# A change to a kernel

A Trainium2 kernel in raw Bass. Each change is traced through the code before it is run; then its result is given, and at the end why.

## The inputs

From the reference program:

~~~python
kernel_name = 'mk_vit_tower_d2_tok_img1024_r4_a0db8c'
~~~

The reference program's inputs, by name, type and shape:

~~~text
x: float32 [16, 3, 96, 96]
L0_tok_W_lin: float32 [256, 768]
L0_tok_b_lin: float32 [256]
L0_tok_class_token: float32 [1, 1, 256]
L0_tok_position_embeddings: float32 [1, 37, 256]
L0_attn_norm1_w: float32 [256]
L0_attn_norm2_w: float32 [256]
L0_attn_g_wq: float32 [256, 256]
L0_attn_g_kv_down: float32 [256, 64]
L0_attn_g_k_up: float32 [64, 64]
L0_attn_g_v_up: float32 [64, 64]
L0_attn_g_wo: float32 [256, 256]
L0_attn_l_wq: float32 [256, 256]
L0_attn_l_wk: float32 [256, 64]
L0_attn_l_wv: float32 [256, 64]
L0_attn_l_wo: float32 [256, 256]
L0_ffn_gate_w: float32 [32, 256]
L0_ffn_gate_bias: float32 [32]
L0_ffn_expert_gate: float32 [32, 128, 256]
L0_ffn_expert_up: float32 [32, 128, 256]
L0_ffn_expert_down: float32 [32, 256, 128]
L0_ffn_shared_gate: float32 [256, 256]
L0_ffn_shared_up: float32 [256, 256]
L0_ffn_shared_down: float32 [256, 256]
L1_attn_qkv_w: float32 [768, 256]
L1_attn_qkv_b: float32 [768]
L1_attn_out_w: float32 [256, 256]
L1_attn_out_b: float32 [256]
L1_ffn_w1: float32 [1024, 256]
L1_ffn_b1: float32 [1024]
L1_ffn_w2: float32 [256, 1024]
L1_ffn_b2: float32 [256]
~~~

## The kernel

This version passes the check below. Parts that the changes do not touch are left out, as marked.

~~~python
from contextlib import ExitStack
import concourse.bass as bass
from concourse import mybir
B = 16
PATCH, GRID = 16, 6
S = GRID * GRID + 1
T = B * S
D = 256
P = 128
C = D // P
KT = 3 * PATCH * PATCH // P
HEADS, KVH, HD = 16, 4, 16
LAT = 64
HALF = T // 2
HB = B // 2
PAIRS = B // 2
EP = 64
ROWS = 64 + S
TP = 640
HALFPOS = HEADS // 2
G4 = HEADS // KVH
VP = 2 * HD
EC = HEADS * S
EXPERTS, TOPK, GROUPS, PER_GROUP = 32, 8, 4, 8
SHARED = 2
UNITS = EXPERTS + SHARED
INNER = 128
EW = 3 * D
TT = 5
FF = 1024
FC = FF // P
DVE_CHUNKS, ACT_CHUNKS, POOL_CHUNKS = (4, 5), 4, (6, 7)
ROUTED_SCALING = 2.5
LN_EPS, RMS_EPS = 1e-5, 1e-6
START_BUSY = 16
BUSY = ((7, (0, 4, 14)), (0, (5, 0, 10)), (3, (5, 0, 8)), (7, (6, 4, 14)), (3, (5, 4, 10)))
LEAD = 3
QK_UNITS = ((0, 0), (1, 0), (2, 0), (2, 1), (0, 1), (1, 1))
ACT_VARIANTS = 2
WPIECES, VPIECES = 8, 8
WPIECE, VPIECE = C * FF // WPIECES, PAIRS * HEADS * 2 * (HD + 1) // VPIECES
VZ = 1 + VPIECES + 2
QP, MIN_RANGE = 127.0, 1e-6
ROUND = 1.5 * 2.0 ** 23
CONST_COLS, VEC_COLS = {}, {}
def _columns(table, widths):
    at = 0
    for name, width in widths:
        table[name] = (at, at + width)
        at += width
    return at
NCONST = _columns(CONST_COLS, [
# ... lines 53 to 55 left out
NVEC = _columns(VEC_COLS, [
    ("pos", C * S), ("base", C * S), ("norm1", C), ("norm2", C), ("qkv_b", 6), ("out_b", C),
    ("b1", FC), ("b2", C), ("gate_bias", EXPERTS)])
NBF = P + S
def program(nc, x, w_lin, consts, consts_bf, vecs, g_wq, g_down, g_k, g_v, g_wo, l_wq, l_wk, l_wv, l_wo,
            gate_w, experts, qkv_w, out_w, w1, w2, weights, out):
    f32, f32r, bf16 = mybir.dt.float32, mybir.dt.float32r, mybir.dt.bfloat16
    ALU, ACT, AX = mybir.AluOpType, mybir.ActivationFunctionType, mybir.AxisListType
    with ExitStack() as ctx:
        def sb(name, shape, dt=f32):
            return ctx.enter_context(nc.sbuf_tensor(name, shape, dt))
        def sem(name):
            return ctx.enter_context(nc.semaphore(name))
# ... lines 69 to 82 left out
        OT = G4 * PAIRS * S
# ... lines 84 to 87 left out
        w1_sb = sb("w1_sb", [P, C * FF])
        w2_sb = sb("w2_sb", [P, FC * D])
# ... lines 90 to 93 left out
        xc = sb("xc", [P, C, T])
        sq = sb("sq", [P, C, T])
        x0 = sb("x0", [P, C, T])
        xn = sb("xn", [P, C, TP])
        ars = sb("ars", [P, T])
        ars0 = sb("ars0", [P, T])
        var = sb("var", [P, T])
        nt = sb("nt", [P, T])
# ... lines 102 to 104 left out
        PAIRCOLS = C * 4 * 2 * S
# ... lines 106 to 120 left out
        on = sb("on", [P, 2, 2, P])
# ... lines 122 to 142 left out
        NRING = 4
# ... lines 144 to 156 left out
        pk = sb("pk", [P, 4])
# ... lines 158 to 163 left out
        eps = sb("eps", [P, 4])
        spare = sb("spare", [P, 16])
        rc = sb("rc", [P, G4 * S])
        psum = ctx.enter_context(nc.psum_tensor("psum", [P, 8, 512], f32))
        ps = [psum[:, i, :] for i in range(8)]
        def const(name, rows=P):
            a, b = CONST_COLS[name]
            return cst[0:rows, a:b]
        def vector(name):
            a, b = VEC_COLS[name]
            return vec[:, a:b]
        ident_bf = cstb[:, 0:P]
        causal_bf = cstb[:, P:P + S]
        def half(hf):
            return slice(hf * HALF, (hf + 1) * HALF)
        def image(b):
            return slice(b * S, (b + 1) * S)
# ... lines 181 to 183 left out
        s_wo_w = sem("output_weights_loaded")
        s_ffw = sem("ffn_weights_loaded")
        s_moe_w = sem("router_and_last_attention_weights_loaded")
        s_ring = [sem(f"expert_loaded{i}") for i in range(NRING)]
        s_init = sem("buffers_initialised")
        s_vz = sem("zeros_and_ones_beside_the_values_ready")
        s_zero = sem("zeros_for_warming_up")
        s_tok = sem("embedding_summed")
        s_h = sem("stream_ready")
        s_mean = sem("mean_summed")
        s_cent = sem("tokens_centred")
        s_sq = sem("squares_ready")
        s_var = sem("variance_summed")
        s_ars = sem("table_rsqrt_ready")
        s_xw = sem("tokens_weighted")
        s_xn = sem("normalised_ready")
        s_x0 = sem("attention_stream_ready")
        s_lat = sem("latent_summed")
        s_latv = sem("latent_copied")
        s_proj = sem("qk_projected")
        s_qcp = sem("qk_copied")
        s_swap = sem("qk_rows_exchanged")
        s_rope = sem("rope_products_ready")
        s_rsum = sem("rope_summed")
        s_rscaled = sem("rope_scaled")
        s_qsq = sem("qk_squares_ready")
        s_qms = sem("qk_mean_square_summed")
        s_qars = sem("qk_table_rsqrt_ready")
        s_qk = sem("qk_ready")
# ... lines 213 to 252 left out
        s_pk = sem("peaks_ready")
# ... lines 254 to 273 left out
        s_pool_own = sem("pool_step")
        block = ctx.enter_context(nc.Block())
        NPROJ = 3 * 2
        def cent_count(n, hf):
            return 2 * {0: 0, 2: 1, 3: 2, 4: 3}[n] + hf + 1
        def score_bank(a, p):
            return 4 + 2 * (p % 2) if a < 2 else 6
        def head_at(hd):
            return hd // 4 % 2 * HALFPOS + hd // 8 * 4 + hd % 4
        def variants(engine, dst, src, p, c):
            shape = [P, 4, 2 * S]
            return engine.tensor_tensor(dst[:, p % 2, c, :, :],
                                        src[:, c, 2 * p * S:2 * (p + 1) * S].unsqueeze(1).broadcast_to(shape),
                                        const("onehot4").unsqueeze(2).broadcast_to(shape), ALU.mult)
        def store_weights(engine, q):
            engine.dma_start(weights.rearrange("e (t q k) -> e t q k", t=TT, q=4)[:, :, q, :], wtr[32 * q:32 * q + 32, :, :])\
                .then_inc(s_wout, 16)
        @block.sync
        def _(sp):
# ... lines 293 to 297 left out
            sp.dma_start(lv_sb[:], l_wv).then_inc(s_attn_w[1], 16)
            sp.dma_start(w1_sb[:], w1).then_inc(s_ffw, 16)
            sp.dma_start(w2_sb[:], w2).then_inc(s_ffw, 16)
            sp.wait_ge(s_tok, 2)
            sp.dma_start(wo_sb, g_wo).then_inc(s_wo_w, 16)
# ... lines 303 to 310 left out
            def load_expert(u, expert):
                i = u % NRING
                sp.wait_ge(s_wsh, u + 1 - NRING)
                sp.wait_ge(s_wsl, u + 1 - NRING)
                sp.dma_start(ring[i], expert).then_inc(s_ring[i], 16)
            def spread_weights(i, row):
                sp.dma_start(wb[:, i, :], row.broadcast_to([P, T])).then_inc(s_wb[i], 16)
            for u in range(NRING, 2 * NRING):
                load_expert(u, experts[u, :, :])
# ... lines 320 to 340 left out
            for hf in range(2):
                sp.wait_ge(s_fin, 2 * hf + 1)
                sp.dma_start(out[:, 0, half(hf)], x0[:, 0, half(hf)]).then_inc(s_out, 16)
            sp.wait_ge(s_out, 64)
        @block.gpsimd
        def _(pool):
            nc.gpsimd.memset(eps[:, 0:1], LN_EPS).then_inc(s_init, 1)
            nc.gpsimd.memset(eps[:, 1:2], RMS_EPS * LN_EPS / (1.0 + RMS_EPS)).then_inc(s_init, 1)
            nc.gpsimd.memset(eps[:, 2:3], RMS_EPS).then_inc(s_init, 1)
            nc.gpsimd.memset(xn[:, :, T:TP], 0.0).then_inc(s_init, 1)
            nc.gpsimd.memset(latent[:, T:TP], 0.0).then_inc(s_init, 1)
            nc.gpsimd.memset(qt[:, :, T:TP], 0.0).then_inc(s_init, 1)
            nc.gpsimd.memset(e[:, :, EC:], 1.0).then_inc(s_init, 1)
            def norm_weighted(n, weight):
                src = x0 if n == 1 else xc
                for hf in range(2):
                    if n == 1:
                        pool.wait_ge(s_x0, 2 + hf + 1)
                    else:
                        pool.wait_ge(s_cent, cent_count(n, hf))
                    for c in range(C):
                        ins = nc.gpsimd.tensor_scalar(xn[:, c, half(hf)], src[:, c, half(hf)],
                                                      weight[:, c:c + 1], 0.0, ALU.mult, ALU.add)
                    ins.then_inc(s_xw, 1)
            def rope_sums(a):
                for u in range(NPROJ):
                    n = a * NPROJ + u
                    pool.wait_ge(s_rope, n + 1)
                    if n >= 2:
                        pool.wait_ge(s_qk, n - 1)
                    nc.gpsimd.tensor_tensor(rt[:, u % 2, :], ra[:, u % 2, :], rb[:, u % 2, :], ALU.add)\
                        .then_inc(s_rsum, 1)
                    pool.wait_ge(s_rsum, n + 1)
                    pool.wait_ge(s_qars, n + 1)
                    nc.gpsimd.tensor_tensor(rt[:, u % 2, :], rt[:, u % 2, :], rs[:, u % 2, :], ALU.mult)\
                        .then_inc(s_rscaled, 1)
            pool.wait_ge(s_tok, 2)
            nc.gpsimd.memset(region[:, OT:OT + V4], 0.0).then_inc(s_vz, 1)
            norm_weighted(0, vector("norm1"))
            rope_sums(0)
            norm_weighted(1, vector("norm2"))
            rope_sums(1)
            def low_part(u, i):
                pool.wait_ge(s_wsh, u + 1)
                nc.gpsimd.tensor_tensor(wl[i], ring[i], wh[i].bitcast(f32), ALU.subtract)\
                    .then_inc(s_wsl, 1)
            def activation_low_part(n, j):
                pool.wait_ge(s_ah, n + 1)
                nc.gpsimd.tensor_tensor(al[:, j, :], act[:, j, :], ah[:, j, :].bitcast(f32), ALU.subtract)\
                    .then_inc(s_alp, 1)
            for i in range(NRING):
                low_part(i, i)
            for n in range(2 * SHARED):
                activation_low_part(n, n % 2)
            def quantise_piece(k):
                w, wq_ = ((w1_sb, w1q), (w2_sb, w2q))[k // WPIECES]
                cols = slice(k % WPIECES * WPIECE, (k % WPIECES + 1) * WPIECE)
                nc.gpsimd.tensor_scalar(w[:, cols], w[:, cols], inv[:, k // WPIECES:k // WPIECES + 1], ROUND,
                                        ALU.mult, ALU.add).then_inc(s_wqt, 1)
                pool.wait_ge(s_wqt, k + 1)
                nc.gpsimd.tensor_scalar(wq_[:].rearrange("p c n -> p (c n)")[:, cols], w[:, cols], 1.0, -ROUND,
                                        ALU.mult, ALU.add).then_inc(s_wq, 1)
            def clear_piece(k):
                cols = slice(k * VPIECE, (k + 1) * VPIECE)
                nc.gpsimd.memset(region[:, cols], 0.0).then_inc(s_vz, 1)
            for u in range(NRING, UNITS):
                low_part(u, u % NRING)
                k = u - NRING
                if k == 0:
                    pool.wait_ge(s_sc, 1)
                    pool.wait_ge(s_wo, 4)
                if k < 2 * WPIECES:
                    quantise_piece(k)
                elif k < 2 * WPIECES + VPIECES:
                    clear_piece(k - 2 * WPIECES)
                elif k == 2 * WPIECES + VPIECES:
                    pool.wait_ge(s_vz, 1 + VPIECES)
                    pool.wait_ge(s_wsl, u + 1)
                    for b in range(2):
                        nc.gpsimd.memset(v16[64 * b:64 * b + S, :, :, b, HD:HD + 1], 1.0).then_inc(s_vz, 1)
                    pool.wait_ge(s_vz, VZ)
            pool.wait_ge(s_qkev, 4)
            for p in range(PAIRS):
                if p >= 2:
                    pool.wait_ge(s_s, 2 * PAIRS + p - 1)
                for c in range(C):
                    ins = variants(nc.gpsimd, qvar, qt, p, c)
                    if c == C - 1:
                        ins.then_inc(s_qvar, 1)
            pool.wait_ge(s_sc, 5)
            for i, ch in enumerate(POOL_CHUNKS):
                nc.gpsimd.tensor_scalar(hid[:, ch, :], hid[:, ch, :], inv[:, 3:4], ROUND, ALU.mult, ALU.add)\
                    .then_inc(s_hqs, 1)
                pool.wait_ge(s_hqs, i + 1)
                nc.gpsimd.tensor_scalar(hidq[:, ch, :], hid[:, ch, :], 1.0, -ROUND, ALU.mult, ALU.add)\
                    .then_inc(s_hqp, 1)
        @block.scalar
        def _(act_e):
            own = [0]
            def link(ins):
                own[0] += 1
                ins.then_inc(s_act_own, 1)
                act_e.wait_ge(s_act_own, own[0])
            for k in range(LEAD):
                act_e.dma_start(w_lin_sb[:, k, :], w_lin[:, k, :]).then_inc(s_x[k], 16)
            act_e.dma_start(cst[:], consts).then_inc(s_cst, 16)
            act_e.dma_start(vec[:], vecs).then_inc(s_cst, 16)
            act_e.dma_start(nt[:, 0:NBF], consts_bf).then_inc(s_cst, 16)
            for k in range(LEAD, KT):
                act_e.dma_start(w_lin_sb[:, k, :], w_lin[:, k, :]).then_inc(s_x[k], 16)
# ... lines 451 to 455 left out
            warmed = [0]
            def load_table(func):
                k = warmed[0]
                warmed[0] += 1
                nc.scalar.activation(spare[:, k:k + 1], eps[:, 0:1], func)
            def norm(n, mean=True, eps_at=0):
                load_table(ACT.Abs_reciprocal_sqrt)
                for hf in range(2):
                    if mean:
                        act_e.wait_ge(s_cent, cent_count(n, hf))
                        src = xc
                    else:
                        act_e.wait_ge(s_x0, 2 + hf + 1)
                        src = x0
                    nc.scalar.activation(sq[:, :, half(hf)], src[:, :, half(hf)], ACT.Square).then_inc(s_sq, 1)
                for hf in range(2):
                    act_e.wait_ge(s_var, 2 * n + hf + 1)
                    nc.scalar.activation(ars[:, half(hf)], ps[2 + hf][:, 0:HALF], ACT.Abs_reciprocal_sqrt,
                                         bias=eps[:, eps_at:eps_at + 1]).then_inc(s_ars, 1)
            def layer_norm_scale(hf):
                act_e.wait_ge(s_xn, hf + 1)
                nc.scalar.activation(var[:, half(hf)], ps[2 + hf][:, 0:HALF], ACT.Copy)
                nc.scalar.activation(ars0[:, half(hf)], ps[2 + hf][:, 0:HALF], ACT.Abs_reciprocal_sqrt,
                                     bias=eps[:, 0:1]).then_inc(s_ars, 1)
            def latent_copied(hf):
                act_e.wait_ge(s_lat, hf + 1)
                nc.scalar.activation(latent[:, half(hf)], ps[2 + hf][0:LAT, 0:HALF], ACT.Copy).then_inc(s_latv, 1)
            def key_variants(a, hf):
                act_e.wait_ge(s_qk, a * NPROJ + QK_UNITS.index((2, hf)) + 1)
                if a == 1:
                    act_e.wait_ge(s_s, PAIRS)
                for g in range(ACT_VARIANTS):
                    ins = nc.scalar.activation(km[:, 0, g, half(hf)], sq[:, 0, half(hf)], ACT.Copy,
                                               scale=const("onehot4")[:, g:g + 1])
                ins.then_inc(s_km, 1)
            def qk_units(a):
                for u in range(NPROJ + 1):
                    n = a * NPROJ + u
                    if a == 0 and u < 2:
                        layer_norm_scale(u)
                    if a == 0 and 1 <= u < 3:
                        latent_copied(u - 1)
                    if u < NPROJ:
                        act_e.wait_ge(s_proj, n + 1)
                        if n >= 2:
                            act_e.wait_ge(s_swap, n - 1)
                        nc.scalar.activation(qcopy[:, u % 2, :], ps[4 + 2 * (u % 2)][:, 0:HALF], ACT.Copy)\
                            .then_inc(s_qcp, 1)
                        nc.scalar.activation(sq2[:, u % 2, :], ps[4 + 2 * (u % 2)][:, 0:HALF], ACT.Square)\
                            .then_inc(s_qsq, 1)
                    if u >= 1:
                        m = n - 1
                        act_e.wait_ge(s_qms, m + 1)
                        if m >= 2:
                            act_e.wait_ge(s_qk, m - 1)
                        nc.scalar.activation(rs[:, (u - 1) % 2, :], ps[(u - 1) % 2][:, 0:HALF],
                                             ACT.Abs_reciprocal_sqrt, bias=eps[:, 2:3]).then_inc(s_qars, 1)
                    if u >= 2 and QK_UNITS[u - 2][0] == 2:
                        key_variants(a, QK_UNITS[u - 2][1])
            def outputs_copied(g):
                act_e.wait_ge(s_ott, 2 * g + 2)
                src = ps[2 + g % 2][:].rearrange("p (i w) -> p i w", i=4)
                for c in range(C):
                    dst = ot[:, c, 4 * g * S:4 * (g + 1) * S].rearrange("p (i s) -> p i s", i=4)
                    ins = nc.scalar.activation(dst, src[:, :, 64 * c:64 * c + S], ACT.Identity,
                                               bias=vector("qkv_b")[:, 4 + c:5 + c])
                ins.then_inc(s_ot, 1)
            def last_key_variants(p):
                if p >= 2:
                    act_e.wait_ge(s_sq_s, p - 1)
                for g in range(4):
                    ins = nc.scalar.activation(kvar[:, p % 2, 1, g, :], kt[:, 1, 2 * p * S:2 * (p + 1) * S], ACT.Copy,
                                               scale=const("onehot4")[:, g:g + 1])
                ins.then_inc(s_kvar1, 1)
# ... lines 530 to 547 left out
            for a in range(2):
# ... lines 549 to 560 left out
                attention(a)
            def high_part(u, i, r, reused=True):
                act_e.wait_ge(s_ring[i], r * 16 + 16)
                if reused:
                    act_e.wait_ge(s_down, 2 * (u - NRING + 1))
                    act_e.wait_ge(s_wsl, u - NRING + 1)
                nc.scalar.activation(wh[i], ring[i], ACT.Copy).then_inc(s_wsh, 1)
            AHEAD = 2
            for i in range(NRING):
# ... lines 570 to 572 left out
            for hf in range(2):
                act_e.wait_ge(s_xn, 4 + hf + 1)
                nc.scalar.activation(xh[:, :, half(hf)], xn[:, :, half(hf)], ACT.Copy).then_inc(s_xh, 1)
            act_e.wait_ge(s_log, 1)
            nc.scalar.activation(sig[:].rearrange("p t n -> p (t n)"), ps[6][:, 0:TT * EXPERTS], ACT.Sigmoid)\
                .then_inc(s_sig, 1)
            load_table(ACT.Silu)
            def expert_unit(n, j, gate, bank=4):
                act_e.wait_ge(s_g, n + 1)
                nc.scalar.activation(gate, ps[bank][:, 0:HALF], ACT.Silu).then_inc(s_sg, 1)
                act_e.wait_ge(s_act, n + 1)
                nc.scalar.activation(ah[:, j, :], act[:, j, :], ACT.Copy).then_inc(s_ah, 1)
            for i in range(SHARED):
                for j in range(2):
# ... lines 587 to 611 left out
            for hf in range(2):
                for c in range(C):
                    act_e.wait_ge(s_qkps, 4 * hf + c + 1)
                    nc.scalar.activation(qt[:, c, half(hf)], ps[4 + 2 * c + hf][:, 0:HALF], ACT.Identity,
                                         bias=vector("qkv_b")[:, c:c + 1]).then_inc(s_qkev, 1)
            for b in range(4):
                if b == 0:
# ... lines 619 to 633 left out
            for ch in range(FC):
                act_e.wait_ge(s_f1, ch + 1)
                bank = 4 + 2 * (ch % 2)
                nc.scalar.activation(hid[:, ch, :].rearrange("p (h t) -> p h t", h=2), psum[:, bank:bank + 2, 0:HALF],
                                     ACT.Gelu, bias=b1s[:, ch:ch + 1], scale=sxw[:, 0:1]).then_inc(s_hid, 1)
            act_e.wait_ge(s_sc, 5)
            for ch in range(ACT_CHUNKS):
                nc.scalar.activation(hid[:, ch, :], hid[:, ch, :], ACT.Copy, bias=ROUND, scale=inv[:, 3:4])\
                    .then_inc(s_hs, 1)
            for hf in range(2):
                act_e.wait_ge(s_fin, 2 * hf + 2)
                act_e.dma_start(out[:, 1, half(hf)], x0[:, 1, half(hf)]).then_inc(s_out, 16)
        @block.vector
        def _(dve):
            own = [0]
            def link(ins):
                own[0] += 1
                ins.then_inc(s_dve, 1)
                dve.wait_ge(s_dve, own[0])
            def bc(ap, dims):
                return ap.broadcast_to(dims)
            def newton(y, v, t, eps_at, factor=1.0):
                link(nc.vector.scalar_tensor_tensor(t, v, eps[:, eps_at:eps_at + 1], y, ALU.add, ALU.mult))
                link(nc.vector.scalar_tensor_tensor(t, t, -0.5 * factor, y, ALU.mult, ALU.mult))
                link(nc.vector.scalar_tensor_tensor(y, t, 1.5 * factor, y, ALU.add, ALU.mult))
            def centre(n):
                for hf in range(2):
                    dve.wait_ge(s_mean, cent_count(n, hf))
                    nc.vector.tensor_tensor(xc[:, :, half(hf)], h[:, :, half(hf)],
                                            bc(ps[hf][:, 0:HALF].unsqueeze(1), [P, C, HALF]), ALU.subtract)\
                        .then_inc(s_cent, 1)
            def norm_apply(n, count, eps_at=0, factor=1.0):
                for hf in range(2):
                    dve.wait_ge(s_ars, count + hf + 1)
                    t, y = nt[:, half(hf)], ars[:, half(hf)]
                    link(nc.vector.scalar_tensor_tensor(t, ps[2 + hf][:, 0:HALF], eps[:, eps_at:eps_at + 1], y,
                                                        ALU.add, ALU.mult))
                    link(nc.vector.scalar_tensor_tensor(t, t, -0.5 * factor, y, ALU.mult, ALU.mult))
                    link(nc.vector.scalar_tensor_tensor(t, t, 1.5 * factor, y, ALU.add, ALU.mult))
                    if n < 2:
                        dve.wait_ge(s_xw, 2 * n + hf + 1)
                    nc.vector.tensor_tensor(xn[:, :, half(hf)], (xn if n < 2 else xc)[:, :, half(hf)],
                                            bc(t.unsqueeze(1), [P, C, HALF]), ALU.mult).then_inc(s_xn, 1)
            def layer_norm_stream(hf):
                dve.wait_ge(s_ars, 2 + hf + 1)
                newton(ars0[:, half(hf)], var[:, half(hf)], nt[:, half(hf)], 0)
                for c in range(C):
                    ins = nc.vector.tensor_tensor(x0[:, c, half(hf)], xc[:, c, half(hf)], ars0[:, half(hf)],
                                                  ALU.mult)
                ins.then_inc(s_x0, 1)
            def reduce_peaks(k, n, bank, count):
                dve.wait_ge(s_pkt, count)
                nc.vector.tensor_reduce(pk1[0:1, k:k + n], ps[bank][0:1, 0:n * P].rearrange("p (n c) -> p n c", n=n),
                                        AX.X, ALU.max).then_inc(s_pk1, 1)
            def scales_of(k, n, bank, count):
                dve.wait_ge(s_pkb, count)
                link(nc.vector.tensor_scalar(scale[:, k:k + n], ps[bank][:, 0:n], MIN_RANGE, 1.0 / QP,
                                             ALU.max, ALU.mult))
                return nc.vector.reciprocal(inv[:, k:k + n], scale[:, k:k + n])
            def qk_units(a):
                names = (("cos_g", "sin_g"), ("cos_l", "sin_l"))[a]
                cos, sin = (bc(const(x).unsqueeze(1), [P, HB, S]) for x in names)
                def images(ap):
                    return ap.rearrange("p (b s) -> p b s", s=S)
                for u in range(NPROJ + 1):
                    n = a * NPROJ + u
                    if u < NPROJ:
                        dve.wait_ge(s_swap, n + 1)
                        b0 = 4 + 2 * (u % 2)
                        if n >= 2:
                            dve.wait_ge(s_rsum, n - 1)
                        nc.vector.tensor_tensor(images(rb[:, u % 2, :]), images(ps[b0 + 1][:, 0:HALF]), sin,
                                                ALU.mult)
                        dve.wait_ge(s_qsq, n + 1)
                        nc.vector.tensor_tensor(images(ra[:, u % 2, :]), images(ps[b0][:, 0:HALF]), cos,
                                                ALU.mult).then_inc(s_rope, 1)
                    if u >= 1:
                        w, k = u - 1, (u - 1) % 2
                        dve.wait_ge(s_qars, n)
                        y, t = rs[:, k, :], rn[:]
                        if n >= 2:
                            dve.wait_ge(s_qk, n - 1)
                        link(nc.vector.scalar_tensor_tensor(t, ps[k][:, 0:HALF], eps[:, 2:3], y, ALU.add, ALU.mult))
                        link(nc.vector.scalar_tensor_tensor(t, t, -0.5, y, ALU.mult, ALU.mult))
                        dve.wait_ge(s_rscaled, n)
                        j, hf = QK_UNITS[w]
                        dst = qt[:, j, half(hf)] if j < 2 else sq[:, 0, half(hf)]
                        ins = nc.vector.scalar_tensor_tensor(dst, t, 1.5, rt[:, k, :], ALU.add, ALU.mult)
                        ins.then_inc(s_qk, 1)
                    if u >= 2 and QK_UNITS[u - 2][0] == 2:
                        hf = QK_UNITS[u - 2][1]
                        for g in range(ACT_VARIANTS, 4):
                            ins = nc.vector.tensor_scalar(km[:, 0, g, half(hf)], sq[:, 0, half(hf)],
                                                          const("onehot4")[:, g:g + 1], None, ALU.mult)
                        ins.then_inc(s_kmv, 1)
            def normalise_grouped(a, p):
                n = a * PAIRS + p
                dve.wait_ge(s_o, n + 1)
                bank = ps[p % 2]
                if n >= 1:
                    dve.wait_ge(s_on, n)
                link(nc.vector.reciprocal(rc[:], bank[:, G4 * S:2 * G4 * S]))
                nc.vector.tensor_tensor(ot4[:, :, p * S:(p + 1) * S],
                                        bank[:, 0:G4 * S].rearrange("p (g s) -> p g s", g=G4),
                                        rc[:].rearrange("p (g s) -> p g s", g=G4), ALU.mult).then_inc(s_on, 1)
            def normalise_outputs(p):
# ... lines 740 to 748 left out
                nc.vector.tensor_tensor(on[:, p % 2, :, :].rearrange("p b (h d) -> p h b d", h=HALFPOS),
                                        o[:, :, :, 0:HD],
                                        bc(den.unsqueeze(3), [P, HALFPOS, 2, HD]), ALU.mult).then_inc(s_on, 1)
            nc.vector.memset(zeros[:], 0.0).then_inc(s_zero, 1)
            dve.wait_ge(s_cst, 48)
            nc.vector.tensor_copy(cstb[:], nt[:, 0:NBF]).then_inc(s_init, 1)
            link(nc.vector.tensor_tensor(posb[:].rearrange("p c s -> p (c s)"), vector("pos"), vector("base"),
                                         ALU.add))
            for hf in range(2):
                dve.wait_ge(s_tok, hf + 1)
                for c in range(C):
                    ins = nc.vector.tensor_tensor(
                        h[:, c, half(hf)].rearrange("p (b s) -> p b s", s=S),
                        ps[2 * c + hf][:, 0:HALF].rearrange("p (b s) -> p b s", s=S),
                        bc(posb[:, c, :].unsqueeze(1), [P, HB, S]), ALU.add)
                ins.then_inc(s_h, 1)
            centre(0)
            norm_apply(0, 0, 1, (1.0 + RMS_EPS) ** -0.5)
            for a in range(2):
                if a == 1:
                    norm_apply(1, 4, 2)
                qk_units(a)
                for p in range(PAIRS):
                    normalise_grouped(a, p)
                    if a == 0 and p in (1, 3):
                        layer_norm_stream(p // 2)
                    if a == 1 and p == 1:
                        dve.wait_ge(s_ffw, 32)
                    if a == 1 and p in (1, 4):
                        nc.vector.tensor_reduce(pk[:, p // 4:p // 4 + 1], (w1_sb, w2_sb)[p // 4][:], AX.X, ALU.max,
                                                apply_absolute_value=True).then_inc(s_pk, 1)
                for hf in range(2):
                    dve.wait_ge(s_wo, 2 * a + hf + 1)
                    for m in range(C):
                        dst, src = (z[:, m, half(hf)].rearrange("p (q b s) -> p q b s", b=2, s=S)
                                    for z in ((x0, tmp)[a], x0))
                        ins = nc.vector.tensor_tensor(
                            dst, src, ps[4 + 2 * m + hf][:, 0:HALF].rearrange("p (b q s) -> p q b s", b=2, s=S),
                            ALU.add)
                    if a == 0:
                        ins.then_inc(s_x0, 1)
                    else:
                        link(ins)
                        nc.vector.tensor_tensor(h[:, :, half(hf)], h[:, :, half(hf)], tmp[:, :, half(hf)], ALU.add)\
                            .then_inc(s_h, 1)
            centre(2)
            reduce_peaks(0, 2, 6, 1)
            norm_apply(2, 6)
            for hf in range(2):
                dve.wait_ge(s_xh, hf + 1)
                nc.vector.tensor_tensor(xl[:, :, half(hf)], xn[:, :, half(hf)], xh[:, :, half(hf)].bitcast(f32),
                                        ALU.subtract).then_inc(s_xs, 1)
            scales_of(0, 2, 7, 1).then_inc(s_sc, 1)
            def shared_product(n, j):
                dve.wait_ge(s_sg, n + 1)
                dve.wait_ge(s_u, n + 1)
                nc.vector.tensor_tensor(act[:, j, :], sg[:, j, :], ps[5 + 2 * j][:, 0:HALF], ALU.mult).then_inc(s_act, 1)
            dve.wait_ge(s_sig, 1)
            bias = bc(vector("gate_bias").unsqueeze(1), [P, TT, EXPERTS])
            link(nc.vector.tensor_tensor(choice[:], sig[:], bias, ALU.add))
            for t in range(TT):
                for g in range(GROUPS):
                    ins = nc.vector.max(top[:, t, g, :], choice[:, t, g * PER_GROUP:(g + 1) * PER_GROUP])
            link(ins)
            link(nc.vector.tensor_tensor(gsum[:], top[:, :, :, 0], top[:, :, :, 1], ALU.add))
            mine = bc(gsum[:].unsqueeze(3), [P, TT, GROUPS, GROUPS])
            others = bc(gsum[:].unsqueeze(2), [P, TT, GROUPS, GROUPS])
            nc.vector.tensor_tensor(gcmp[:], others, mine, ALU.is_gt)
            link(nc.vector.tensor_tensor(geq[:], others, mine, ALU.is_equal))
# ... lines 818 to 849 left out
            def expert_unit(n, j, gate, weight):
                dve.wait_ge(s_sg, n + 1)
                nc.vector.tensor_tensor(gu[:, j, :], gate, weight, ALU.mult).then_inc(s_mulc, 1)
                dve.wait_ge(s_u, n + 1)
                dve.wait_ge(s_mulc, n + (1 - 2 * SHARED))
                nc.vector.tensor_tensor(act[:, j, :], gu[:, j, :], ps[5][:, 0:HALF], ALU.mult).then_inc(s_act, 1)
                dve.wait_ge(s_ah, n + 1)
                nc.vector.tensor_tensor(al[:, j, :], act[:, j, :], ah[:, j, :].bitcast(f32), ALU.subtract)\
                    .then_inc(s_al, 1)
# ... lines 859 to 909 left out
            nc.vector.tensor_reduce(pk[:, 2:3], xn[:, :, 0:T], AX.XY, ALU.max, apply_absolute_value=True)\
                .then_inc(s_pk, 1)
            reduce_peaks(2, 1, 7, 2)
            scales_of(2, 1, 7, 2).then_inc(s_sc, 1)
# ... lines 914 to 923 left out
            link(ins)
            nc.vector.tensor_reduce(pk[:, 3:4], peak[:], AX.X, ALU.max).then_inc(s_pk, 1)
            reduce_peaks(3, 1, 3, 3)
            scales_of(3, 1, 3, 3).then_inc(s_sc, 1)
# ... lines 928 to 948 left out
        def _(pe):
            def mm(out_, lhsT, rhs, start, stop):
                return nc.tensor.matmul(out_, lhsT, rhs, start=start, stop=stop, skip_group_check=True)
            def keep_busy(bank, count, lhsT=ident_bf, rhs=cstb[:, 0:1].broadcast_to([P, HALF])):
                for _ in range(count):
                    mm(ps[bank][:, 0:HALF], lhsT, rhs, True, True)
            def norm(n, mean=True):
                spare_bank, busy = BUSY[n]
                if n:
# ... lines 958 to 974 left out
            def latent_sums(hf):
                pe.wait_ge(s_xn, hf + 1)
                pe.wait_ge(s_ars, 2 + hf + 1)
                for c in range(C):
                    ins = mm(ps[2 + hf][0:LAT, 0:HALF], down_sb[:, c, :], xn[:, c, half(hf)], c == 0, c == C - 1)
                ins.then_inc(s_lat, 1)
            def qk_units(a):
                for u in range(NPROJ + 1):
                    n = a * NPROJ + u
                    if u < NPROJ:
                        j, hf = QK_UNITS[u]
                        if a == 0 and 1 <= u < 3:
                            latent_sums(u - 1)
                        pe.wait_ge(s_xn, 2 * a + hf + 1)
                        if a == 0 and j == 2:
                            pe.wait_ge(s_latv, hf + 1)
                        if u >= 2:
                            pe.wait_ge(s_rope, n - 1)
                        bank = ps[4 + 2 * (u % 2)][:, 0:HALF]
                        if j == 2 and a == 0:
                            ins = mm(bank, gk_sb[:], latent[:, half(hf)], True, True)
                        else:
                            for c in range(C):
                                w = wq_sb[a][:, c, j * P:(j + 1) * P] if j < 2 else lk_sb[:, c, :]
                                ins = mm(bank, w, xn[:, c, half(hf)], c == 0, c == C - 1)
                        ins.then_inc(s_proj, 1)
                    if u >= 1:
                        pe.wait_ge(s_qsq, n)
                        if u >= 3:
                            pe.wait_ge(s_qk, n - 2)
                        mm(ps[(u - 1) % 2][:, 0:HALF], const("headmean"), sq2[:, (u - 1) % 2, :], True, True)\
                            .then_inc(s_qms, 1)
                    if u < NPROJ:
                        pe.wait_ge(s_qcp, n + 1)
                        mm(ps[4 + 2 * (u % 2) + 1][:, 0:HALF], const("swap"), qcopy[:, u % 2, :], True, True)\
                            .then_inc(s_swap, 1)
# ... lines 1011 to 1024 left out
            def scores(a, p):
                n = a * PAIRS + p
                b0 = score_bank(a, p)
                if a < 2:
                    if p >= 2:
                        pe.wait_ge(s_e, n - 1)
                    for gp in range(2):
                        rows = slice(64 * gp, 64 * gp + 64)
                        for b in range(2):
                            mm(ps[b0 + gp][64 * b:64 * b + 64, 0:HALFPOS * S].rearrange("p (h s) -> p h s", s=S),
                               ident_bf[rows, rows], causal_bf[rows, :].unsqueeze(1).broadcast_to([64, HALFPOS, S]),
                               True, False)
                else:
                    pe.wait_ge(s_dg, p + 1)
                    pe.wait_ge(s_qvar, p + 1)
                    if p >= 1:
                        pe.wait_ge(s_e, n)
                    for gp in range(2):
                        mm(ps[b0 + gp][0:ROWS, 0:HALFPOS * S], pairs_r[:, 0:ROWS],
                           dg[:, p % 2, gp * HALFPOS:(gp + 1) * HALFPOS, :].rearrange("p h s -> p (h s)"),
                           True, False)
                if a == 2:
                    for c in range(C):
                        cols = slice(c * 4 * S, (c + 1) * 4 * S)
                        for r in range(2):
                            rows = slice(64 * r, 64 * r + 64)
                            for b in range(2):
                                ins = mm(ps[b0 + r][64 * b:64 * b + S, cols].rearrange("p (g s) -> p g s", g=4),
                                         kt[rows, c, image(2 * p + b)],
                                         qvar[rows, p % 2, c, :, b * S:(b + 1) * S], False, True)
                    ins.then_inc(s_s, 1)
                    return
                for k in range(0, HALFPOS, 2):
                    for gp in range(2):
                        for b in range(2):
                            cols, rows = image(2 * p + b), slice(64 * gp, 64 * gp + 64)
                            out_ = ps[b0 + gp][64 * b:64 * b + S, :]
                            ins = mm(out_[:, k * S:(k + 2) * S].rearrange("p (c s) -> p c s", c=C),
                                     km[rows, 0, k // 2, cols], qt[rows, :, cols], False, True)
                ins.then_inc(s_s, 1)
# ... lines 1065 to 1078 left out
            def weighted_values(p):
                pe.wait_ge(s_e, 2 * PAIRS + p + 1)
                if p >= 2:
                    pe.wait_ge(s_on, 2 * PAIRS + p - 1)
                for hd in range(HEADS):
                    at = head_at(hd) * S
                    rows = slice(64 * (hd % 2), 64 * (hd % 2) + EP)
                    cols = slice(hd // 2 * 2 * (HD + 1), (hd // 2 + 1) * 2 * (HD + 1))
                    ins = mm(ps[p % 2][rows, cols], e[0:ROWS, p % 2, at:at + EP],
                             v16[0:ROWS, p, hd, :, :].rearrange("p b d -> p (b d)"), True, True)
                ins.then_inc(s_o, 1)
            def transposes(p):
                pe.wait_ge(s_on, 2 * PAIRS + p + 1)
                g = p // 2
                if p % 2 == 0 and g >= 2:
                    pe.wait_ge(s_ot, g - 1)
                for b in range(2):
                    at = ((p % 2) * 2 + b) * P
                    ins = nc.tensor.transpose(ps[2 + g % 2][:, at:at + P], on[:, p % 2, b, :], const("ident"))
                ins.then_inc(s_ott, 1)
            def project_grouped(a):
                N = HALF // 2
                for hf in range(2):
                    pe.wait_ge(s_on, a * PAIRS + PAIRS // 2 * (hf + 1))
                    for m in range(C):
                        for b in range(2):
                            for g in range(G4):
                                ins = mm(ps[4 + 2 * m + hf][:, b * N:(b + 1) * N], wo_sb[:, b, g, m * P:(m + 1) * P],
                                         ot4[:, g, hf * N:(hf + 1) * N], g == 0, g == G4 - 1)
                    ins.then_inc(s_wo, 1)
            def project_out():
                for hf in range(2):
                    pe.wait_ge(s_ot, 2 * (hf + 1))
                    for m in range(C):
                        for c in range(C):
                            ins = mm(ps[4 + 2 * m + hf][:, 0:HALF], outw_sb[:, c, m * P:(m + 1) * P],
                                     ot[:, c, half(hf)], c == 0, c == C - 1)
                    ins.then_inc(s_wo, 1)
            def half_ready(a, hf):
                pe.wait_ge(s_qk, a * NPROJ + (NPROJ // 2, NPROJ)[hf])
                pe.wait_ge(s_km, 2 * a + hf + 1)
                pe.wait_ge(s_kmv, 2 * a + hf + 1)
            def attention(a):
                lead = 1 if a == 2 else 0
                for p in range(PAIRS + 2 + lead):
                    if a == 2 and p < PAIRS:
                        row_scores(p)
                    if a == 2 and p == lead:
                        pe.wait_ge(s_v, 6)
                    if a < 2 and p == PAIRS // 2:
                        half_ready(a, 1)
                    if 0 <= p - lead < PAIRS:
                        scores(a, p - lead)
                    if 0 <= p - lead - 1 < PAIRS:
                        if a < 2 and p == 1:
                            pe.wait_ge(s_v, a + 1)
                            pe.wait_ge(s_qk, NPROJ * (a + 1))
                        if a < 2:
                            grouped_values(a, p - 1)
                        else:
                            weighted_values(p - 2)
                    if a == 2 and 0 <= p - lead - 2:
                        transposes(p - 3)
            def peak_rows(k, n, bank, count):
                pe.wait_ge(s_pk, count)
                for q in range(n):
                    ins = mm(ps[bank][0:1, q * P:(q + 1) * P], pk[:, k + q:k + q + 1], const("ident"), True, True)
                ins.then_inc(s_pkt, 1)
            def peak_broadcast(k, n, bank, count):
                pe.wait_ge(s_pk1, count)
                mm(ps[bank][:, 0:n], const("ones", 1), pk1[0:1, k:k + n], True, True).then_inc(s_pkb, 1)
            pe.wait_ge(s_zero, 1)
            keep_busy(7, START_BUSY, zeros[:, 0:P], zeros[:, 0:HALF])
            for k in range(KT):
                pe.wait_ge(s_x[k], 32)
# ... lines 1154 to 1185 left out
            def seed(m):
                for hf in range(2):
                    mm(ps[2 * m + hf][:, 0:HALF], const("ident"), h[:, m, half(hf)], True, False)
# ... lines 1189 to 1199 left out
            def three(out_, parts_w, parts_x, start, stop):
                (w_hi, w_lo), (x_hi, x_lo) = parts_w, parts_x
                mm(out_, w_hi, x_hi, start, False)
                mm(out_, w_hi, x_lo, False, False)
                return mm(out_, w_lo, x_hi, False, stop)
# ... lines 1205 to 1270 left out
            pe.wait_ge(s_down, 2 * UNITS)
            mm(ps[7][0:1, 0:1], const("ones")[:, 0:1], const("ones")[:, 0:1], True, True).then_inc(s_acc, 1)
            norm(3)
            for hf in range(2):
# ... lines 1275 to 1333 left out
    def put(name, a):
        lo, hi = CONST_COLS[name]
        c[:, lo:hi] = a
# ... lines 1337 to 1361 left out
    def chunks(w):
        k, n = w.shape
        return np.ascontiguousarray(w.reshape(k // P, P, n).transpose(1, 0, 2))
# ... lines 1365 to 1369 left out
    def put(name, rows):
        lo, hi = VEC_COLS[name]
        v[:, lo:hi] = rows.reshape(P, hi - lo)
# ... lines 1373 to 1388 left out
    def by_group(w):
        rows = w.reshape(KVH, C, 2, HD, D).transpose(0, 3, 2, 1, 4).reshape(KVH, HD, G4, D)
        padded = np.zeros((KVH, 2, HD, 2, G4, D), w.dtype)
        for b in range(2):
            padded[:, b, :, b] = rows
        return padded.reshape(P, 2, G4, D)
# ... lines 1395 to 1415 left out
_ORDER = ["x", "w_lin", "consts", "consts_bf", "vecs", "g_wq", "g_down", "g_k", "g_v", "g_wo", "l_wq", "l_wk",
          "l_wv", "l_wo", "gate_w", "experts", "qkv_w", "out_w", "w1", "w2"]
def kernel(**inputs):
# ... lines 1419 to 1424 left out
    args = [nc.dram_tensor(f"in_{k}", arrays[k].shape, mybir.dt.from_np(arrays[k].dtype), kind="ExternalInput").ap()
            for k in _ORDER]
    out = nc.dram_tensor("out", (P, C, T), mybir.dt.float32, kind="ExternalOutput").ap()
    weights = nc.dram_tensor("weights", (EXPERTS, TT * P), mybir.dt.float32, kind="Internal").ap()
# ... lines 1429 to 1433 left out
~~~

## The check

Each version is built for the chip and then run in the instruction-level simulator with its race detector on. The run must end, and the outputs must be finite and agree with the reference within bounds. A version can fail by a data race, a semaphore race, a deadlock, NaN or inf, wrong values, a read of memory that it has not written, or a refusal by the build. The simulator fills memory that was never written with NaN and refuses most reads of bytes that still belong to an earlier tile.

## Change 1, to the kernel above

~~~diff
--- before.py
+++ after.py
@@ -35,6 +35,7 @@
 START_BUSY = 16
 BUSY = ((7, (0, 4, 14)), (0, (5, 0, 10)), (3, (5, 0, 8)), (7, (6, 4, 14)), (3, (5, 4, 10)))
 LEAD = 3
+ATTENTION_BUSY = 12
 QK_UNITS = ((0, 0), (1, 0), (2, 0), (2, 1), (0, 1), (1, 1))
 ACT_VARIANTS = 2
 WPIECES, VPIECES = 8, 8
@@ -374,10 +375,26 @@
                     pool.wait_ge(s_qars, n + 1)
                     nc.gpsimd.tensor_tensor(rt[:, u % 2, :], rt[:, u % 2, :], rs[:, u % 2, :], ALU.mult)\
                         .then_inc(s_rscaled, 1)
+            own = [0]
+            def link(ins):
+                own[0] += 1
+                ins.then_inc(s_pool_own, 1)
+                pool.wait_ge(s_pool_own, own[0])
+            def layer_norm_stream(hf):
+                pool.wait_ge(s_ars, 2 + hf + 1)
+                y, v, t = ars0[:, half(hf)], var[:, half(hf)], nt[:, half(hf)]
+                link(nc.gpsimd.tensor_tensor(t, v, y, ALU.mult))
+                link(nc.gpsimd.tensor_tensor(t, t, y, ALU.mult))
+                link(nc.gpsimd.tensor_scalar(t, t, -0.5, 1.5, ALU.mult, ALU.add))
+                link(nc.gpsimd.tensor_tensor(t, t, y, ALU.mult))
+                nc.gpsimd.tensor_tensor(x0[:, :, half(hf)], xc[:, :, half(hf)],
+                                        t.unsqueeze(1).broadcast_to([P, C, HALF]), ALU.mult).then_inc(s_x0, 1)
             pool.wait_ge(s_tok, 2)
             nc.gpsimd.memset(region[:, OT:OT + V4], 0.0).then_inc(s_vz, 1)
             norm_weighted(0, vector("norm1"))
             rope_sums(0)
+            for hf in range(2):
+                layer_norm_stream(hf)
             norm_weighted(1, vector("norm2"))
             rope_sums(1)
             def low_part(u, i):
@@ -474,7 +491,7 @@
                                          bias=eps[:, eps_at:eps_at + 1]).then_inc(s_ars, 1)
             def layer_norm_scale(hf):
                 act_e.wait_ge(s_xn, hf + 1)
-                nc.scalar.activation(var[:, half(hf)], ps[2 + hf][:, 0:HALF], ACT.Copy)
+                nc.scalar.activation(var[:, half(hf)], ps[2 + hf][:, 0:HALF], ACT.Identity, bias=eps[:, 0:1])
                 nc.scalar.activation(ars0[:, half(hf)], ps[2 + hf][:, 0:HALF], ACT.Abs_reciprocal_sqrt,
                                      bias=eps[:, 0:1]).then_inc(s_ars, 1)
             def latent_copied(hf):
@@ -652,10 +669,6 @@
                 dve.wait_ge(s_dve, own[0])
             def bc(ap, dims):
                 return ap.broadcast_to(dims)
-            def newton(y, v, t, eps_at, factor=1.0):
-                link(nc.vector.scalar_tensor_tensor(t, v, eps[:, eps_at:eps_at + 1], y, ALU.add, ALU.mult))
-                link(nc.vector.scalar_tensor_tensor(t, t, -0.5 * factor, y, ALU.mult, ALU.mult))
-                link(nc.vector.scalar_tensor_tensor(y, t, 1.5 * factor, y, ALU.add, ALU.mult))
             def centre(n):
                 for hf in range(2):
                     dve.wait_ge(s_mean, cent_count(n, hf))
@@ -674,13 +687,8 @@
                         dve.wait_ge(s_xw, 2 * n + hf + 1)
                     nc.vector.tensor_tensor(xn[:, :, half(hf)], (xn if n < 2 else xc)[:, :, half(hf)],
                                             bc(t.unsqueeze(1), [P, C, HALF]), ALU.mult).then_inc(s_xn, 1)
-            def layer_norm_stream(hf):
-                dve.wait_ge(s_ars, 2 + hf + 1)
-                newton(ars0[:, half(hf)], var[:, half(hf)], nt[:, half(hf)], 0)
-                for c in range(C):
-                    ins = nc.vector.tensor_tensor(x0[:, c, half(hf)], xc[:, c, half(hf)], ars0[:, half(hf)],
-                                                  ALU.mult)
-                ins.then_inc(s_x0, 1)
+            def weight_peak(k, w):
+                nc.vector.tensor_reduce(pk[:, k:k + 1], w[:], AX.X, ALU.max, apply_absolute_value=True).then_inc(s_pk, 1)
             def reduce_peaks(k, n, bank, count):
                 dve.wait_ge(s_pkt, count)
                 nc.vector.tensor_reduce(pk1[0:1, k:k + n], ps[bank][0:1, 0:n * P].rearrange("p (n c) -> p n c", n=n),
@@ -770,15 +778,13 @@
                 qk_units(a)
                 for p in range(PAIRS):
                     normalise_grouped(a, p)
-                    if a == 0 and p in (1, 3):
-                        layer_norm_stream(p // 2)
-                    if a == 1 and p == 1:
-                        dve.wait_ge(s_ffw, 32)
-                    if a == 1 and p in (1, 4):
-                        nc.vector.tensor_reduce(pk[:, p // 4:p // 4 + 1], (w1_sb, w2_sb)[p // 4][:], AX.X, ALU.max,
-                                                apply_absolute_value=True).then_inc(s_pk, 1)
+                if a == 0:
+                    dve.wait_ge(s_ffw, 32)
+                    weight_peak(0, w1_sb)
                 for hf in range(2):
                     dve.wait_ge(s_wo, 2 * a + hf + 1)
+                    if a == 0:
+                        dve.wait_ge(s_x0, hf + 1)
                     for m in range(C):
                         dst, src = (z[:, m, half(hf)].rearrange("p (q b s) -> p q b s", b=2, s=S)
                                     for z in ((x0, tmp)[a], x0))
@@ -791,6 +797,8 @@
                         link(ins)
                         nc.vector.tensor_tensor(h[:, :, half(hf)], h[:, :, half(hf)], tmp[:, :, half(hf)], ALU.add)\
                             .then_inc(s_h, 1)
+                if a == 0:
+                    weight_peak(1, w2_sb)
             centre(2)
             reduce_peaks(0, 2, 6, 1)
             norm_apply(2, 6)
@@ -1131,6 +1139,8 @@
                         scores(a, p - lead)
                     if 0 <= p - lead - 1 < PAIRS:
                         if a < 2 and p == 1:
+                            if a == 0:
+                                keep_busy(3, ATTENTION_BUSY)
                             pe.wait_ge(s_v, a + 1)
                             pe.wait_ge(s_qk, NPROJ * (a + 1))
                         if a < 2:
~~~

### Trace

1. Hunks in order.
- Constants: `ATTENTION_BUSY = 12`.
- GpSimd: a `link` on `s_pool_own`, and a `layer_norm_stream(hf)` that reads `ars0`, `var`, `xc`, uses `nt` as scratch, writes `x0` and increments `s_x0`. It is called for both halves after `rope_sums(0)`.
- ScalarE: `var` is now written by Identity with bias `eps[:, 0:1]`.
- VectorE: `newton` and its `layer_norm_stream` go; `weight_peak` is added.
- VectorE main loop: the peaks of `w1_sb` and `w2_sb` move to a = 0, with the `s_ffw` wait moved too; a wait `s_x0 >= hf + 1` is added before the residual add. `weight_peak(1, w2_sb)` follows that add.
- TensorE: `keep_busy(3, 12)` at a = 0, p = 1, ahead of the `s_v` wait; it writes bank 3.

2. Arithmetic of the new scale. ScalarE stores var + eps in `var` and rsqrt(var + eps) in `ars0`. GpSimd forms t = v·y, t = t·y, t = -0.5t + 1.5, t = t·y, which is one Newton step, y(1.5 - 0.5·v·y²). The old code did the same with eps added inside. The values agree. All operands are SBUF, which GpSimd may read; PSUM is not touched. The last operation has shape [P, 2, HALF] on both sides, with `t` broadcast by a zero step.

3. Are the inputs there? GpSimd waits `s_ars >= 3` for hf 0 and `>= 4` for hf 1. These come from `layer_norm_scale`, whose increment sits on the second activation, `ars0`; `var` was written just before it on the same engine, and the Trainium skill describes ScalarE's queue as strict FIFO. ScalarE first waits `s_xn >= hf + 1`, so VectorE's `centre(0)` and `norm_apply(0)` for that half are behind it, and `xc` is ready. `eps` column 0 is also the bias of the neighbouring activation, so no new producer is needed there.

4. Can `nt` be overwritten while VectorE uses it? `norm_apply(0)` finishes its last read of `nt` at the `s_xn` increment, which precedes the `s_ars` wait above. The next VectorE use is `norm_apply(1)`, after `s_ars >= 5`. ScalarE's n = 1 pass precedes that with `act_e.wait_ge(s_x0, 2 + hf + 1)`. That depends on what an `s_x0` value of 3 proves, which step 7 takes up.

5. GpSimd links. `s_pool_own` starts at 0 and each of the eight links waits for the running count 1 to 8. In the printed GpSimd block no other line increments it. The dependent chain t→t is ordered by these waits. The final product follows its link as well.

6. Progress. `s_ars` 3 and 4 come at u = 0 and 1 of ScalarE's `qk_units(0)` and need nothing from the new GpSimd block. `rope_sums(0)` needs only the qk units. VectorE's residual waits for `s_wo` from TensorE and `s_x0` from GpSimd; GpSimd's stream needs neither. The `s_ffw` wait at 32 is met by two transfers queued before `sp.wait_ge(s_tok, 2)`. No cycle appears here.

7. `s_x0` by hand. Before, all four increments came from VectorE in order: stream 0, stream 1, residual 0, residual 1. Now there are two producers. GpSimd issues P0 (stream half 0) and P1 (stream half 1). VectorE issues D0 and D1 through `if a == 0: ins.then_inc(s_x0, 1)`.
- hf = 0: `dve.wait_ge(s_x0, 1)`. Only P0 can raise it first, since D0 lies behind this wait. It is sound.
- VectorE then adds into `x0` half 0 and D0 increments.
- hf = 1: `dve.wait_ge(s_x0, 2)`. The value 2 is reached by P0 + P1, or by P0 + D0.
Does anything order P1 before D0? D0 sits behind `s_wo >= 1`, which `project_grouped` raises after `s_on >= 4`; it needs attention products and no P1. VectorE's `weight_peak(0, w1_sb)` takes time but waits on nothing from GpSimd. `s_wo >= 2` follows `s_on >= 8`, again independent of P1. The `s_qk` and `s_rscaled` chains end at `rope_sums(0)`, which precedes the stream on GpSimd. Nothing closes it.

8. Consequence. On a schedule where GpSimd is late, D0 meets the wait meant for P1. VectorE then reads and writes `x0[:, m, half(1)]` while GpSimd may still be writing it. The value 3 that ScalarE waits for is likewise reachable as P0 + D0 + D1, so the protection in step 4 is weakened. If GpSimd happens to finish both halves first, the numbers are right, yet P1 and D0 remain unordered increments with a threshold between them. The Trainium skill states engines run independently and synchronise only through semaphores, so program position on two engines does not order them.

9. The other `s_x0` users. GpSimd's own `norm_weighted(1)` waits 3 and 4; only two of the four increments are GpSimd's and D1 lies behind D0 on VectorE, so 3 implies a D0. ScalarE's wait at 4 is the full total, and is sound.

10. Peaks. `s_pk` still counts w1 then w2, reaching 2 before `centre(2)`. `w1_sb` is overwritten only by `quantise_piece`, after `s_sc >= 1` and `s_wo >= 4`, and `s_sc` follows `reduce_peaks`. `weight_peak(1, w2_sb)` is covered by the earlier `s_ffw` wait of 32. Columns `pk[:, 0:1]` and `pk[:, 1:2]` match the old ones.

11. Bank 3. Its earlier readers on the printed path are VectorE's `norm_apply(0)`, ScalarE's `layer_norm_scale(1)` and `latent_copied(1)`. TensorE waited `s_latv >= 2` at unit (2, 1), behind all of them. Scores use banks 4 to 7 and `normalise_grouped` reads 0 and 1. The filler stands ahead of `pe.wait_ge(s_v, a + 1)`; whether the value projection occupies bank 3 lies in `up_sums`, which is left out, so that stays undecided.

12. Weighing. The value, `nt`, deadlock and peak questions close, with `nt` depending on `s_x0`. The fault on the printed lines is `dve.wait_ge(s_x0, hf + 1)` at hf = 1, which VectorE's own half-0 increment can satisfy in place of GpSimd's second. The unordered increments exist on every schedule, while the data overlap in `x0` needs a late GpSimd. A bank 3 conflict is possible but unseen. The forecast is a semaphore race on `s_x0`.

Verdict before the run: it fails with a semaphore race (chance of passing: 17 in 100).

### Result

The version failed with a semaphore race.

~~~text
SemaphoreRace: DVE (I-1165) waits for semaphore $128 attention_stream_ready >= 2, which can be met by Pool (I-266) (incremented it to 2) and also by DVE (I-1162) (incremented it to 3): on hardware the wait may pass after either.
~~~

## Trying a fix

Step 7 found it: I-1165 is the half-1 wait `s_x0 >= 2`, I-266 is P1, and I-1162 is D0. Nothing orders P1 before D0. A repair can make D0 follow both GpSimd increments; one wait for 2 before the residual loop does so and keeps every later total.

~~~diff
--- before.py
+++ after.py
@@ -782,8 +782,7 @@
                     dve.wait_ge(s_ffw, 32)
                     weight_peak(0, w1_sb)
+                    dve.wait_ge(s_x0, 2)
                 for hf in range(2):
                     dve.wait_ge(s_wo, 2 * a + hf + 1)
-                    if a == 0:
-                        dve.wait_ge(s_x0, hf + 1)
                     for m in range(C):
                         dst, src = (z[:, m, half(hf)].rearrange("p (q b s) -> p q b s", b=2, s=S)
~~~

Before the loop only GpSimd can have raised `s_x0`, so 2 proves both streams done. VectorE's increments then come third and fourth, and the waits for 3 and 4 on GpSimd and ScalarE cover both streams and protect `nt`. GpSimd's streams need neither `s_wo` nor a residual, so no cycle forms. The remaining risk is the filler's write to bank 3 against left-out code; the earlier run reached the residual without naming it, which weighs towards a pass. Chance of passing: 88 in 100.

The patched version passed the check.

The run confirms that the patch closes the race on `s_x0` in the simulator; the patched version was not run on a chip. The patch cures the fault but adds more order than needed: VectorE's half-0 residual needs only GpSimd's first stream and now waits for both, so its overlap with the second stream is given up. The printed code shows no other wait to mend. The moved peaks and the filler were not tested alone.

## Why change 1 failed

The rule behind the message: an increment that a wait does not count is safe when it is ordered after the wait, or after the increments that the wait counted. VectorE's own half-0 increment was neither. Before the change VectorE made all four increments on one queue, and the waits for 3 and 4 were on other engines. The Trainium skill says that engines synchronise only through semaphores, so on a chip a late second stream could let VectorE add into `x0` half 1 while GpSimd still writes it; that was not run.

The trace in hindsight. The forecast was right, and step 7 decided it. Step 11 is false where it lists bank 3's "earlier readers on the printed path": the embedding add reads `ps[2 * c + hf]`, bank 3 at c = 1, hf = 1, and ScalarE's `norm` at n = 0 reads `ps[2 + hf]`, bank 3 at hf = 1; both reads come before the `s_xn` increment of that half, so nothing changes. Step 11 left the value projection undecided, under a name, `up_sums`, that no printed line bears; the patched version keeps `keep_busy(3, ATTENTION_BUSY)`, so the simulator accepts it. Step 8's side remark, value 3 as P0 + D0 + D1, is sound arithmetic, and the patched version rules that sum out by ordering P1 before D0. Its conclusion that the protection of `nt` in step 4 is weakened is false, as is step 4's reliance on the value 3: ScalarE's `norm` passes both waits, 3 and 4, before its first rsqrt, so `s_ars >= 5` stands behind the full total of 4, which includes P1. The patched version keeps the moved peaks and the `nt` scratch as well.

To carry over. When a change moves some of a semaphore's increments to a second engine, recount every wait on it: a threshold that some increment can help reach in place of another engine's step does not prove that step. It does prove it when that increment is ordered after the wait, or after the increments that the wait counts.
